# A change to a kernel

A Trainium2 kernel in raw Bass. Each change is traced through the code before it is run; then its result is given, and at the end why.

## The inputs

The reference program's inputs, by name, type and shape:

~~~text
L0_attn_x: float32 [1, 2048, 128]
L0_attn_ln1_w: float32 [128]
L0_attn_mu_r: float32 [128]
L0_attn_mu_k: float32 [128]
L0_attn_mu_v: float32 [128]
L0_attn_mu_w: float32 [128]
L0_attn_mu_g: float32 [128]
L0_attn_Wr: float32 [128, 128]
L0_attn_Wk: float32 [128, 128]
L0_attn_Wv: float32 [128, 128]
L0_attn_Wg: float32 [128, 128]
L0_attn_Wo: float32 [128, 128]
L0_attn_w0: float32 [128]
L0_attn_wA: float32 [128, 64]
L0_attn_wB: float32 [64, 128]
L0_attn_u: float32 [16, 8]
L0_attn_gn_w: float32 [16, 8]
L0_attn_gn_b: float32 [16, 8]
L0_attn_ln2_w: float32 [128]
L0_attn_ffn_w1: float32 [128, 512]
L0_attn_ffn_w2: float32 [512, 128]
L0_ffn_w_switch: float32 [128, 8]
L0_ffn_b_switch: float32 [8]
L0_ffn_w1: float32 [8, 128, 512]
L0_ffn_b1: float32 [8, 512]
L0_ffn_w2: float32 [8, 512, 128]
L0_ffn_b2: float32 [8, 128]
L0_c: float32 [1, 128]
L0_wmod: float32 [128, 768]
L1_attn_in_proj_w: float32 [512, 128]
L1_attn_conv_w: float32 [256, 1, 4]
L1_attn_conv_b: float32 [256]
L1_attn_x_proj_w: float32 [296, 256]
L1_attn_dt_proj_w: float32 [256, 8]
L1_attn_dt_proj_b: float32 [256]
L1_attn_A_log: float32 [256, 16]
L1_attn_D_param: float32 [256]
L1_attn_out_proj_w: float32 [128, 256]
L1_ffn_gate_w: float32 [16, 128]
L1_ffn_expert_bias: float32 [16]
L1_ffn_w_gate: float32 [16, 128, 128]
L1_ffn_w_up: float32 [16, 128, 128]
L1_ffn_w_down: float32 [16, 128, 128]
L1_ffn_shared_gate_w: float32 [128, 128]
L1_ffn_shared_up_w: float32 [128, 128]
L1_ffn_shared_down_w: float32 [128, 128]
L1_c: float32 [1, 128]
L1_wmod: float32 [128, 768]
~~~

## The kernel

This version passes the check below. Parts that the changes do not touch are left out, as marked.

~~~python
import itertools
from contextlib import ExitStack
import concourse.bass as bass
from concourse import mybir
P = 128
T = 2048
N = 512
NCH = T // N
WD_AT = 38600
ARENA_W = WD_AT + 3 * 17 * P
NT = T // P
H, DK = 16, 8
LORA = 64
# ... lines 14 to 19 left out
NS = 16
# ... lines 21 to 27 left out
LAST = NCH - 1
# ... lines 29 to 31 left out
def by_turn(*parts):
    table = {}
    for q, name, i in sorted(itertools.chain(*parts), key=lambda item: item[0]):
        table.setdefault(q, []).append((name, i))
# ... lines 36 to 85 left out
VEC = ["ln1_w", "mu_r", "mu_k", "mu_v", "mu_w", "mu_g", "w0", "u", "gn_w", "gn_b", "ln2_w",
       "c0", "c1", "b_rows", "eps5", "eps6", "two", "one", "x_low", "x_sign", "w_low", "w_sign",
# ... lines 88 to 90 left out
CST = {"head_sum": P, "gn_mean": P, "gn_centre": P, "reduce": 2 * 32, "spread": DK * P}
# ... lines 92 to 98 left out
def columns(widths):
    at, out = 0, {}
    for name, w in widths.items():
# ... lines 102 to 107 left out
    return ([(f"centre{k}", i) for i in range(NCH)] + [(f"var{k}", i) for i in range(NCH)],
            [(f"sq{k}", i) for i in range(NCH)] + each_chunk(f"ln{k}", f"rs{k}"),
            each_chunk(f"norm{k}", f"mod{k}"))
def rmsnorm(k):
    return (each_chunk(f"ms{k}"), [(f"sq{k}", i) for i in range(NCH)] + each_chunk(f"ln{k}", f"rs{k}"),
            each_chunk(f"norm{k}"))
ORDER = [0, 2, 4, 6, 1, 3, 5, 7]
NR = NCH * DK
LAG_R = 9
# ... lines 117 to 122 stand in the diff
           31: [("g_silu", 3)]}
RUK_AT, BONUS_AT, V_LO_AT = {22: 3}, {NR - 1: 3}, {}
for _j in range(LAST):
    _q = _j * DK
    PROJECT_AT.update({_q + max(0, 1 - _j): [("v", _j + 1)], _q + 2: [("lora_a", _j + 1)], _q + 3: [("k", _j + 1)], _q + 4: [("lora_b", _j + 1)],
                       _q + 6: [("r", _j + 1)], _q + 7: [("head_ruk", _j)]})
    COPY_AT.update({_q + 2 - (_j > 0): [("v_copy", _j + 1), ("v_hi", _j + 1)], _q + 3: [("lora_tanh", _j + 1)], _q + 4: [("k_copy", _j + 1)],
                    _q + 5: [("w_exp", _j + 1), ("decay", _j + 1)], _q + 7: [("r_copy", _j + 1)]})
    RUK_AT[_q + 2], BONUS_AT[_q + 7], V_LO_AT[_q + 2 - (_j > 0)] = _j, _j, _j + 1
PROJECT_BANK = {("v", 0): (6, ("lnA", 2)), ("lora_a", 0): (7, ("lnA", 3)), ("k", 0): (4, ("mod_copy", 0)), ("lora_b", 0): (5, ("mod_copy1", 0)), ("r", 0): (0, ("lnB", 0)),
                ("v", 1): (3, ("lnB", 3)), ("v", 2): (3, ("r_copy", 1)), ("v", 3): (3, ("r_copy", 2)),
                ("lora_a", 1): (0, ("r_copy", 0)), ("lora_a", 2): (1, ("lnB", 1)), ("lora_a", 3): (0, ("o", 0)),
                ("g", 0): (3, ("r_copy", 3)), ("g", 1): (3, ("g_silu", 0)), ("g", 2): (3, ("g_silu", 1)), ("g", 3): (3, ("g_silu", 2)), ("head_ruk", 3): (1, ("o", 1))}
for _j in range(LAST):
    PROJECT_BANK.update({("k", _j + 1): (3, ("v_copy", _j + 1)), ("lora_b", _j + 1): (_j % 2, ("lora_tanh", _j + 1)), ("r", _j + 1): (3, ("k_copy", _j + 1)),
                         ("head_ruk", _j): (_j % 2, ("w_exp", _j + 1))})
TAIL_PE = {NR - 1: [("gn_centred", 0)], NR + 1: [("gn_centred", 1), ("gn_var", 0), ("gn_var", 1), ("gn_centred", 2)]}
def kv_aside(q):
    return q < NR and q % DK in (3, 7)
def one(*steps):
    return [(s, 0) for s in steps]
def sequences():
    pe, act, dve, pool = [], [], [], []
    engines = {"pe": pe, "act": act, "dve": dve, "pool": pool}
    def add(to, *parts):
        for part in parts:
            to.extend(part)
# ... lines 150 to 161 stand in the diff
        if kv_aside(q):
            pool.append(kv_name(q))
    for q in range(NR + LAG_R - 1):
        i, k = divmod(q, DK)
        if q < NR:
            pe.append((f"spread{ORDER[k]}", i))
            pe += PROJECT_AT.get(q, [])
            if k == 2:
                act.append(("decay_bank", i))
            if kv_aside(q):
                act.append((f"spread_copy{ORDER[k]}", i))
            for step, j in COPY_AT.get(q, ()):
                act += gates(j) if step == "gn_gates" else [(step, j)]
# ... lines 175 to 180 stand in the diff
                dve.append(("bonus", BONUS_AT[q]))
            pool.append((f"prod{ORDER[k]}", i))
            if q in V_LO_AT:
                pool.append(("v_lo", V_LO_AT[q]))
            if kv_aside(q + KV_AHEAD):
                pool.append(kv_name(q + KV_AHEAD))
            if i and k == DK - 1:
                dve.append(("o", i - 1))
        if q >= LAG_R and (q - LAG_R) % 4 == 0:
# ... lines 190 to 195 left out
    add(pe, [("gn_var", 2), ("gn_centred", 3), ("wo_b", 0), ("gn_var", 3), ("wo", 0)], wo(1), one("msC"), wo(2), [("wo_b", 3), ("msC", 1), ("wo", 3), ("msC", 2), ("msC", 3)])
    add(act, gn_rs(0), gates(LAST), *(gn_rs(i) for i in range(1, NCH)), one("sqC"), rs_c(0), [("sqC", 1)], rs_c(1), [("sqC", 2), ("sqC", 3)], rs_c(2), rs_c(3))
    add(dve, gn_norm(0), [("gn_scaled", 1), ("o", LAST), ("gn_err", 1), ("gn_norm", 1)], gn_norm(2), one("x1"), gn_norm(3), [("x1", 1)], norm_c(0), [("x1", 2), ("x1", 3)],
        *(norm_c(i) for i in range(1, NCH)))
    add(pool, one("gn_gate", "f_w_hi"), [("gn_gate", 1), ("gn_gate", 2)], one("f_w_lo"), [("gn_gate", 3)])
    add(pool, each_chunk("f_x_lo"))
    ln_pe, ln_act, ln_dve = layernorm("D")
    for i in range(NCH + 1):
        if i < NCH:
            pe += [(f"up{f}", i) for f in range(NF)] + ([("centreD", i - 2)] if i >= 2 else [])
            act += [(s, i) for s in ("gelu0", "gelu1", "f_hi0", "gelu2", "f_hi1", "gelu3", "f_hi2", "f_hi3")]
            if i >= 2:
                act.append(("sqD", i - 2))
            pool += [("f_lo0", i), ("f_lo2", i)]
            dve.append(("f_lo1", i))
        if i == NCH:
            pe.append(("varD", 0))
# ... lines 213 to 218 left out
    add(pe, one("router"), [("h_turn", t) for t in range(NT // 2)], one("prefix", "totals"), [("h_turn", t) for t in range(NT // 2, NT)], one("slot_turn"),
        [("dispatch", t) for t in range(SCALE_AT)], one("scale_turn"), [("dispatch", t) for t in range(SCALE_AT, NT)], [("e_up", 0), ("e_up", 1)])
    ln_rs = lambda i: [("lnD", i), ("rsD", i)]
    add(act, ln_rs(0), ln_rs(1), [("sqD", 2), ("sqD", 3)], ln_rs(2), ln_rs(3), [("h_turned", 0), ("h_turned", 1)], one("r_exp"),
        [("h_turned", 2), ("h_turned", 3)], one("slot_row", "scale_row", "buf0"), [("e_relu", 1)])
    add(dve, ln_dve, one(*R_STEPS[:8]), [("h_turned_lo", 0)], one(*R_STEPS[8:]))
    for t in range(NT):
        if t % 4 == 2 and t < NT - 4:
            dve.append(("h_turned_lo", t // 4 + 1))
        dve.append(("onehot", t))
        if t in SCALE_STEPS:
            dve.append((SCALE_STEPS[t], 0))
    add(dve, one("buf1"), [("e_relu", 0)])
# ... lines 232 to 247 left out
    add(act, one("a_exp"), [("sqE", 0)], ln_rs(0), [("sqE", 1), ("modE", 0)], ln_rs(1), xb_copy(0), [("sqE", 2), ("modE", 1)], ln_rs(2), xb_copy(1), [("sqE", 3), ("modE", 2)], ln_rs(3),
        [("modE", 3)], u(0), one("dt_w_hi"), xb_copy(2), raw(0), u(1), xb_copy(3), [("gate0_tanh", 0)], raw(1), u(2), [("gate1_tanh", 0), ("z0_silu", 0)], raw(2),
        [("z1_silu", 0)], u(3), one("bc_mid"), sp(0), sp(1), sp(2), sp(3))
    norm_e = lambda i: [("normE", i)]
    rest = lambda i: [("bc_r1", i), ("dt_parts", i)]
    add(dve, [("kept_x", 0), ("kept_x", 1)], sums(0), places(3), one("xb_zero"), [("kept_x", 2)], sums(1), norm_e(0), [("kept_x", 3)], sums(2), norm_e(1), sums(3), conv(0, 0), norm_e(2), conv(1, 0), norm_e(3),
        conv(0, 1), conv(1, 1), one("dt_w"), conv(0, 2), rest(0), conv(1, 2), conv(0, 3), rest(1), conv(1, 3), one("a_neg", "st_zero"), rest(2), [("dt_hi", LAST), ("dt_parts", LAST)],
# ... lines 255 to 333 left out
def build(nc, X_in, vec_in, core_in, cst_in, wA_in, wmod_in, cstB_in, wB1_in, wB2_in, wC_in, sel_in, wD_in, out):
# ... lines 335 to 349 left out
    with ctx:
# ... lines 351 to 354 left out
        vec_loaded, core_loaded, wmod_loaded, cst_loaded, wa_loaded, cstb_loaded, wb_loaded, wc_loaded, out_stored = map(
            sem, ["vec_loaded", "core_loaded", "wmod_loaded", "cst_loaded", "wa_loaded", "cstb_loaded", "wb_loaded", "wc_loaded", "out_stored"])
# ... lines 357 to 369 left out
        def upto(step, i=0):
            engine, n = count[step, i]
            return finished[engine], n
        def done(step, i=0):
            engine, n = count[step, i]
            assert order[engine].pop(0) == (step, i), (step, i)
            return finished[engine], 1
# ... lines 377 to 386 left out
        core = sb("core", [P, core_n])
# ... lines 388 to 394 left out
        ABASE = sb("abase", [P, DI * NS])
        with nc.sbuf_tensor("arena", [P, WD_AT], f32) as ARENA:
# ... lines 397 to 404 left out
        def col(name):
            k = VEC.index(name)
            return vec[:, k:k + 1]
# ... lines 408 to 412 left out
        def C(name, part=slice(None)):
            a, w = cst_at[name]
            return cst[part, a:a + w]
        def W(name, part=slice(None)):
            a, w = wa_at[name]
            return wA[part, a:a + w]
# ... lines 419 to 426 left out
        S = area(0, DK * SV).rearrange("p (v t) -> p v t", v=DK)
        H1 = wC[:, 0:T + 1]
        M0 = area(2 * 2052, T)
        at = DK * SV
        HLN, M2, K, R, DEC, V, G = (area(at + j * T, T) for j in range(7))
        at += 7 * T
        PR = area(at, 8 * N).rearrange("p (s t) -> p s t", s=8)
        v_parts = over_arena("v_parts", WD_AT, 2 * T, f32r).rearrange("p (s t) -> p s t", s=2)
        KVX = over_arena("kv_aside", WD_AT + 2 * T, 2 * N, f32).rearrange("p (s t) -> p s t", s=2)
        WP = over_arena("folded", WD_AT + 2 * T + 2 * N, 4 * P + LORA, f32)
        wp_at = {name: (k * P, wa_at[w][1]) for k, (name, w) in enumerate((n, MIXED[n][0]) for n in ("v", "k", "r", "g", "lora_a"))}
        TA = over_arena("lora_tanh", WD_AT + 2 * T + 2 * N + 4 * P + LORA, N, f32)
        T1, T2, T3 = K, R, DEC
# ... lines 440 to 448 left out
        spread_r = over_arena("spread_r", at + wa_n + cst_at["spread"][0], DK * P, f32r)
# ... lines 450 to 536 left out
        def ch(buf, i, off=0):
            return buf[:, i * N + off:(i + 1) * N + off]
        def half(h, i, rows=P):
            return ps[0:rows, (4 * h + i) * N:(4 * h + i + 1) * N]
        def bank(b, lo=0, hi=P):
            return ps[lo:hi, b * N:(b + 1) * N]
# ... lines 543 to 551 left out
        def _(sp):
# ... lines 553 to 558 left out
            sp.dma_start(cst, cst_in).then_inc(cst_loaded, 16)
            sp.dma_start(wA, wA_in).then_inc(wa_loaded, 16)
# ... lines 561 to 624 left out
        def _(pe):
# ... lines 626 to 643 left out
                last.then_inc(*done(f"mod{layer}"))
            sweep("msB", CORE_("mean"), T2, 0, ["sqB", "normA"])
            def project(name, i):
                b, freed = PROJECT_BANK[name, i]
                pe.wait_ge(*upto(*freed))
                if name == "lora_b":
                    pe.wait_ge(*upto("lora_tanh", i))
                    mm(bank(b), W("wB", slice(0, LORA)), TA[0:LORA], start=True, stop=True).then_inc(*done("lora_b", i))
                elif name == "head_ruk":
# ... lines 653 to 661 stand in the diff
            for name in ("v", "lora_a", "k", "lora_b"):
                project(name, 0)
            def gn_centred(i):
                pe.wait_ge(*upto("o", i))
                pe.wait_ge(*column("scan{}", NR - NCH + i))
                mm(half(1, i), C("gn_centre"), ch(O, i), start=True, stop=True).then_inc(*done("gn_centred", i))
            def gn_var(i):
                pe.wait_ge(*upto("gn_sq", i))
                pe.wait_ge(*(upto("g_silu", LAST) if i == 0 else column("scan{}", NR - 1) if i == 2 else upto("o", LAST - 1 + i // 2)))
                mm(bank(VAR_BANK[i]), C("gn_mean"), ch(T1, i), start=True, stop=True).then_inc(*done("gn_var", i))
            def wo_b(i):
                pe.wait_ge(*upto("gn_b_gate", i))
                pe.wait_ge(*upto("gn_scaled", i))
                mm(half(1, i), W("Wo"), ch(V, i), start=True, stop=False).then_inc(*done("wo_b", i))
            def wo(i):
                pe.wait_ge(*upto("gn_gate", i))
                mm(half(1, i), W("Wo"), ch(O, i), start=False, stop=True).then_inc(*done("wo", i))
            def ms_c(i):
                pe.wait_ge(*upto("sqC", i))
                pe.wait_ge(*upto("gn_norm", i))
                mm(bank(VAR_BANK[i]), CORE_("mean"), ch(T2, i), start=True, stop=True).then_inc(*done("msC", i))
            tail = {"gn_centred": gn_centred, "gn_var": gn_var}
            pe.wait_ge(cst_loaded, 16)
            pe.wait_ge(*upto("spread_r"))
            for q in range(NR + LAG_R - 1):
                i, v = q // DK, ORDER[q % DK]
                if q < NR:
                    if q >= 4:
                        pe.wait_ge(*column("spread_copy{}" if kv_aside(q - 4) else "scan{}", q - 4))
                    else:
                        pe.wait_ge(*upto(("k_copy", "w_exp", "v_copy", "lora_tanh")[q]))
                    for part, ready in enumerate(("v_hi", "v_lo")):
                        pe.wait_ge(*upto(ready, i))
                        last = mm(bank(4 + q % 4), spread_r[:, v * P:(v + 1) * P], ch(v_parts[:, part, :], i), start=(part == 0), stop=(part == 1))
                    last.then_inc(*done(f"spread{v}", i))
# ... lines 697 to 1039 left out
        def _(act):
            A = nc.scalar.activation
            def square_of(step, src, dst, waits, i):
                for w in waits:
                    act.wait_ge(*upto(w, i))
                A(ch(dst, i), src, ACT.Square).then_inc(*done(step, i))
            def square(step, src, dst, waits):
                for i in range(NCH):
                    square_of(step, src(i), dst, waits, i)
            def rsqrt_of(k, h, buf, eps, waits, i):
                for w in waits:
                    act.wait_ge(*upto(w, i))
                A(ch(buf, i), half(h, i), ACT.Ln, bias=eps).then_inc(*done(f"ln{k}", i))
                act.wait_ge(*upto(f"ln{k}", i))
                A(ch(buf, i), ch(buf, i), ACT.Exp, scale=-0.5).then_inc(*done(f"rs{k}", i))
            def rsqrt(k, h, buf, eps, waits):
                for i in range(NCH):
                    rsqrt_of(k, h, buf, eps, waits, i)
            def evict(step, h, dst, func, waits, rows=P, scale=1.0):
                for i in range(NCH):
                    for w in waits:
                        act.wait_ge(*upto(w, i))
                    A(ch(dst, i)[0:rows], half(h, i, rows), func, scale=scale).then_inc(*done(step, i))
            nc.scalar.preload_act_table_set("natural_log_exp_and_others")
            act.wait_ge(vec_loaded, 16)
# ... lines 1065 to 1076 stand in the diff
                act.wait_ge(*upto("v_lo", i))
                A(ch(V, i), ch(G, i), ACT.Copy, scale=col("gn_b")).then_inc(*done("gn_b_gate", i))
                act.wait_ge(*upto("gn_b_gate", i))
                A(ch(G, i), ch(G, i), ACT.Copy, scale=col("gn_w")).then_inc(*done("gn_w_gate", i))
            def projected(name, i):
                return bank(PROJECT_BANK[name, i][0])
            def copy_of(step, name, dst, i, func=ACT.Copy):
# ... lines 1084 to 1091 stand in the diff
                    act.wait_ge(*upto("lora_b", i - 1))
                A(TA[0:LORA], projected("lora_a", i)[0:LORA], ACT.Tanh).then_inc(*done("lora_tanh", i))
            def w_exp(i):
                act.wait_ge(*upto("lora_b", i))
                A(ch(DEC, i), projected("lora_b", i), ACT.Exp, bias=col("w0")).then_inc(*done("w_exp", i))
            def decay(i):
                act.wait_ge(*upto("w_exp", i))
# ... lines 1099 to 1112 stand in the diff
                    if i:
                        act.wait_ge(*upto(f"scan{ORDER[-1]}", i - 1))
                    else:
                        act.wait_ge(*upto("lnB", 2))
                    act.wait_ge(*upto("decay", i))
                    A(bank(2), ch(DEC, i), ACT.Copy).then_inc(*done("decay_bank", i))
                if kv_aside(q):
                    act.wait_ge(*upto(f"spread{v}", i))
                    if q >= 2 * KV_AHEAD:
                        act.wait_ge(*column("scan{}", q - 2 * KV_AHEAD))
                    A(KVX[:, (q // KV_AHEAD) % 2, :], bank(4 + q % 4), ACT.Copy).then_inc(*done(f"spread_copy{v}", i))
                if q == SILU_FROM:
                    nc.scalar.preload_act_table_set("silu_and_others")
                for step, j in COPY_AT.get(q, ()):
                    column_work[step](j)
            nc.scalar.preload_act_table_set("natural_log_exp_and_others")
            def gn_rsqrt(i):
                square_of("gn_sq", half(1, i), T1, ["gn_centred"], i)
                act.wait_ge(*upto("gn_var", i))
                A(ch(T1, i), bank(VAR_BANK[i]), ACT.Ln, bias=col("eps5")).then_inc(*done("gn_ln", i))
                act.wait_ge(*upto("gn_ln", i))
                A(ch(T1, i), ch(T1, i), ACT.Exp, scale=-0.5).then_inc(*done("gn_rs", i))
                act.wait_ge(*upto("gn_rs", i))
                A(ch(T3, i), ch(T1, i), ACT.Square).then_inc(*done("gn_rs2", i))
            def sq_c(i):
                square_of("sqC", ch(HLN, i), T2, ["x1"], i)
            def rsqrt_c(i):
                b = bank(VAR_BANK[i])
                act.wait_ge(*upto("msC", i))
                A(b, b, ACT.Ln, bias=col("eps6")).then_inc(*done("lnC", i))
                act.wait_ge(*upto("lnC", i))
                A(b, b, ACT.Exp, scale=-0.5).then_inc(*done("rsC", i))
# ... lines 1145 to 1156 left out
            nc.scalar.preload_act_table_set("gelu_and_others")
# ... lines 1158 to 1162 left out
            def f_hi(f, i):
# ... lines 1164 to 1166 left out
                A(f_parts[0][:, f, :], GEL[:, f, :], ACT.Copy).then_inc(*done(f"f_hi{f}", i))
            for i in range(NCH):
# ... lines 1169 to 1173 left out
                if i >= 2:
                    square_of("sqD", half(0, i - 2), TB, ["centreD"], i - 2)
            nc.scalar.preload_act_table_set("natural_log_exp_and_others")
            rsqrt_of("D", 1, TB, col("eps5"), ["varD"], 0)
            rsqrt_of("D", 1, TB, col("eps5"), ["varD"], 1)
            square_of("sqD", half(0, 2), TB, ["centreD"], 2)
            square_of("sqD", half(0, 3), TB, ["centreD"], 3)
            for i in range(2, NCH):
                rsqrt_of("D", 1, TB, col("eps5"), ["varD"], i)
            def h_turned(q):
                act.wait_ge(*upto("h_turn", 4 * q + 3))
                A(ch(HT[:, 0, :], q), half(1, q), ACT.Copy).then_inc(*done("h_turned", q))
# ... lines 1186 to 1188 left out
            A(small(1), small(0), ACT.Exp).then_inc(*done("r_exp"))
# ... lines 1190 to 1192 left out
            A(TOKEN_ROW[0], bank(1, 0, NT)[:, 2 * P:3 * P], ACT.Copy).then_inc(*done("slot_row"))
            act.wait_ge(*upto("scale_turn"))
            A(TOKEN_ROW[1], bank(2, 0, NT)[:, 2 * P:3 * P], ACT.Copy).then_inc(*done("scale_row"))
            act.wait_ge(*upto("dispatch", NT - 1))
            A(BUF[:, 0:N], bank(0), ACT.Copy).then_inc(*done("buf0"))
# ... lines 1198 to 1205 left out
            for e in range(E0):
                act.wait_ge(*upto("y_sum", e))
                A(YB[:, 0, e, :], Y32[:, e % 2, :], ACT.Copy).then_inc(*done("y_hi", e))
# ... lines 1209 to 1213 left out
            def xb_copy(i):
                for c in range(DI):
                    act.wait_ge(*upto(f"xb{c}", i))
                    A(XBP[:, c, i * N + 3:(i + 1) * N + 3], half(1 - c, i), ACT.Copy).then_inc(*done(f"xb{c}_copy", i))
                    A(half(1 - c, i), half(1 - c, i), ACT.Identity, scale=col(f"cw{c}_{KC - 1}"), bias=col(f"cb{c}")).then_inc(*done(f"xb{c}_scaled", i))
            def mod_e(i):
                act.wait_ge(*upto("normE", i))
                A(ch(HC, i), ch(HC, i), ACT.Identity, scale=modcol(1, CA), bias=modcol(1, SA)).then_inc(*done("modE", i))
            a0 = VEC.index("A0_0")
            A(ABASE[:], vec[:, a0:a0 + DI * NS], ACT.Exp).then_inc(*done("a_exp"))
# ... lines 1224 to 1234 left out
            def proj_out(i):
                act.wait_ge(*upto("bc", i))
                A(ch(BC, i), half(1, i, BC3), ACT.Copy, scale=col("b_rows")[0:BC3]).then_inc(*done("bc_hi", i))
                A(ch(DT_HI, i), half(1, i)[DT3], ACT.Copy, scale=col("x_sign")[DT3]).then_inc(*done("dt_hi", i))
# ... lines 1239 to 1245 left out
            def bc_mid(i):
                act.wait_ge(*upto("bc_r1", i))
                A(ch(BC, i)[0:64], ch(R1, i)[0:64], ACT.Copy).then_inc(*done("bc_mid", i))
            def gate_tanh(c, i):
                act.wait_ge(*upto(f"gate{c}", i))
                A(ch(DTG[:, c, :], i), half(c, 0) if i == 0 else bank(2 + c), ACT.Tanh, scale=0.5).then_inc(*done(f"gate{c}_tanh", i))
                if i:
                    act.wait_ge(*upto(f"gate{c}_tanh", i))
                    A(ch(DTG[:, c, :], i), ch(DTG[:, c, :], i), ACT.Identity, bias=col("two")).then_inc(*done(f"gate{c}_two", i))
            def softplus(i):
                for c in range(DI):
                    act.wait_ge(*upto(f"dt{c}", i))
                    A(step_size(c, i), dt_bank(c, i), ACT.Softplus, bias=col(f"dt_b{c}")).then_inc(*done(f"sp_{c}", i))
            def z_parts(c, i):
                act.wait_ge(*upto(f"z{c}", i))
                A(ZT[c, i], bank(2 + c), ACT.Tanh, scale=0.5).then_inc(*done(f"z{c}_tanh", i))
                A(ch(Z[:, c, :], i), bank(2 + c), ACT.Copy, scale=0.5).then_inc(*done(f"z{c}_half", i))
                act.wait_ge(*upto(f"z{c}_tanh", i))
                A(ZT[c, i], ZT[c, i], ACT.Identity, bias=col("one")).then_inc(*done(f"z{c}_one", i))
            u(0)
            act.wait_ge(wc_loaded, 32)
            A(DT_WHI, WC_("dtp")[DT3], ACT.Copy, scale=col("w_sign")[DT3]).then_inc(*done("dt_w_hi"))
# ... lines 1268 to 1287 left out
            def rs_f(i):
# ... lines 1289 to 1291 left out
                A(ch(TF, i), bank(2 * (i % 2)), ACT.Ln, bias=col("eps5")).then_inc(*done("lnF", i))
                act.wait_ge(*upto("lnF", i))
                A(ch(TF, i), ch(TF, i), ACT.Exp, scale=-0.5).then_inc(*done("rsF", i))
                if i == NCH - 1:
                    nc.scalar.preload_act_table_set("silu_and_others")
            def y_copy(i):
                for c in range(DI):
                    act.wait_ge(*upto(f"y{NS - 1}_{c}", i))
                    A(ch(U[:, c, :], i), bank(c + 2 * (i % 2)), ACT.Copy).then_inc(*done(f"y_copy_{c}", i))
            def gam(i):
                act.wait_ge(*upto("m_out", i))
                A(GAM(i), bank(2 * (i % 2)), ACT.Copy, scale=modcol(1, GA)).then_inc(*done("gam", i))
            def mod_f(i):
                act.wait_ge(*upto("normF", i))
                A(ch(HD, i), ch(HD, i), ACT.Identity, scale=modcol(1, CB), bias=modcol(1, SB_)).then_inc(*done("modF", i))
            def g_act(i):
                act.wait_ge(*upto("g_router", i))
                if i < LAST:
                    A(scores(i, 0), scores(i, 1), ACT.Exp, scale=-1.0).then_inc(*done("g_act", i))
                    act.wait_ge(*upto("g_act", i))
                    A(scores(i, 1), scores(i, 0), ACT.Identity, bias=col("one")).then_inc(*done("g_one", i))
                else:
                    A(scores(i, 0), scores(i, 1), ACT.Tanh, scale=0.5).then_inc(*done("g_act", i))
            def x_hi(i):
                act.wait_ge(*upto("modF", i))
                A(ch(x_parts[:, 0, :], i), ch(HD, i), ACT.Copy).then_inc(*done("x_hi", i))
            act.wait_ge(*upto("a_neg"))
            def decays(q):
# ... lines 1320 to 1323 left out
                for c in range(DI):
# ... lines 1325 to 1328 left out
                    A(bank(6 + c), ch(DTG[:, c, :], i), ACT.Exp,
                      scale=ABASE[:, c * NS + n:c * NS + n + 1]).then_inc(*done(f"dec{n}_{c}", i))
                if q in MID_AT:
                    bc_mid(MID_AT[q])
            def split(k):
# ... lines 1334 to 1336 left out
                A(w_parts[0][:, wd_part(k), :], raw_part(k), ACT.Copy).then_inc(*done("w_hi", k))
            def turned(i):
# ... lines 1339 to 1341 left out
                A(WT[i], bank(TURN_BANK[i], 0, E1), ACT.Copy).then_inc(*done("g_turned", i))
# ... lines 1343 to 1351 left out
            def gate_copy(m):
# ... lines 1353 to 1357 left out
                A(GATED[k], bank(5), ACT.Copy).then_inc(*done(f"hg_copy{e}", i))
# ... lines 1359 to 1363 left out
            nc.scalar.preload_act_table_set("silu_and_others")
            def h_hi(q):
# ... lines 1366 to 1371 left out
                A(H_HI[q % H_PARTS], HW[q % H_RING], ACT.Copy).then_inc(*done(f"h_hi{e}", i))
# ... lines 1373 to 1389 left out
        def _(dve):
            tt, ts, stt = nc.vector.tensor_tensor, nc.vector.tensor_scalar, nc.vector.scalar_tensor_tensor
            red = nc.vector.tensor_reduce
            dve.wait_ge(*upto("c_exp"))
            ts(mtmp[:, 2:4], mtmp[:, 0:2], 1.0, None, ALU.add).then_inc(*done("c_one"))
# ... lines 1395 to 1397 left out
            tt(mtmp[:, 4:6], mtmp[:, 0:2], vec[:, VEC.index("c0"):VEC.index("c1") + 1], ALU.mult).then_inc(*done("c_silu"))
            nc.vector.memset(S[:, :, 0:1], 0.0).then_inc(*done("s_zero"))
            def norm_of(k, h, dst, buf, layer, scale, shift, i):
                dve.wait_ge(*upto(f"rs{k}", i))
                tt(ch(dst, i), half(h, i), ch(buf, i), ALU.mult).then_inc(*done(f"norm{k}", i))
                dve.wait_ge(*upto(f"norm{k}", i))
                ts(ch(dst, i), ch(dst, i), modcol(layer, scale), modcol(layer, shift), ALU.mult, ALU.add).then_inc(*done(f"mod{k}", i))
            def norm(k, h, dst, buf, layer, scale, shift):
                for i in range(NCH):
                    norm_of(k, h, dst, buf, layer, scale, shift, i)
            def norm_a(i):
                dve.wait_ge(*upto("rsA", i))
                tt(ch(HLN, i), half(0, i), ch(T1, i), ALU.mult).then_inc(*done("normA", i))
            def mod_a(i):
                dve.wait_ge(*upto("normA", i))
                ts(ch(HLN, i), ch(HLN, i), modcol(0, CA), modcol(0, SA), ALU.mult, ALU.add).then_inc(*done("modA", i))
            m3 = mod[:].rearrange("p (k s) -> p k s", s=3)
            g3, a3, s3 = (mtmp[:, 8 + 4 * k:12 + 4 * k] for k in range(3))
# ... lines 1416 to 1418 left out
            def mod_plus(layer, copied, plus_one):
                dve.wait_ge(*upto(copied))
                ts(m3[:, 2 * layer:2 * layer + 2, 1], m3[:, 2 * layer:2 * layer + 2, 1], 1.0, None, ALU.add).then_inc(*done(plus_one))
            norm_a(0)
            norm_a(1)
            mod_copy(0, "mod_copy")
            mod_plus(0, "mod_copy", "mod_ca")
            dve.wait_ge(*upto("mod_ca"))
            mod_a(0)
            mod_a(1)
# ... lines 1429 to 1442 stand in the diff
            dve.wait_ge(*upto("mod_abs"))
            ts(a3, a3, GATE_FLOOR, None, ALU.max).then_inc(*done("mod_floor"))
# ... lines 1445 to 1450 stand in the diff
                stt(ch(M2, i), ch(R, i), col("u"), ch(K, i), ALU.mult, ALU.mult).then_inc(*done("ruk", i))
            def bonus(i):
                dve.wait_ge(*upto("head_ruk", i))
                tt(ch(BONUS, i), bank(PROJECT_BANK["head_ruk", i][0]), ch(V, i), ALU.mult).then_inc(*done("bonus", i))
            def kv(q):
                i, v = q // DK, ORDER[q % DK]
                dve.wait_ge(*upto(f"spread{v}", i))
                if q % DK == 0:
                    dve.wait_ge(*upto("k_copy", i))
                tt(bank(4 + q % 4), bank(4 + q % 4), ch(K, i), ALU.mult).then_inc(*done(f"kv{v}", i))
            def o(i):
# ... lines 1462 to 1467 stand in the diff
                    kv(q + 1)
                if kv_aside(q):
                    dve.wait_ge(*upto("decay_bank", i))
                if q % DK == 0:
                    dve.wait_ge(*upto("decay", i))
# ... lines 1473 to 1478 stand in the diff
                    bonus(BONUS_AT[q])
                if i and q % DK == DK - 1:
                    o(i - 1)
            def gn_scaled(i):
                dve.wait_ge(*upto("gn_rs", i))
                stt(ch(O, i), half(1, i), -0.5, ch(T1, i), ALU.mult, ALU.mult).then_inc(*done("gn_scaled", i))
            def gn_norm(i):
                b = bank(VAR_BANK[i])
                dve.wait_ge(*upto("gn_rs2", i))
                stt(b, b, EPS_GN, ch(T3, i), ALU.add, ALU.mult).then_inc(*done("gn_err", i))
                dve.wait_ge(*upto("gn_err", i))
                stt(ch(O, i), b, -3.0, ch(O, i), ALU.add, ALU.mult).then_inc(*done("gn_norm", i))
            def x1(i):
                dve.wait_ge(*upto("wo", i))
                tt(ch(HLN, i), half(1, i), ch(HLN, i), ALU.add).then_inc(*done("x1", i))
            def norm_c(i):
                b = bank(VAR_BANK[i])
                dve.wait_ge(*upto("rsC", i))
                stt(ch(M0, i), ch(HLN, i), col("ln2_w"), b, ALU.mult, ALU.mult).then_inc(*done("normC", i))
                stt(ch(f_x_parts[:, 0, :], i), ch(HLN, i), col("ln2_w"), b, ALU.mult, ALU.mult).then_inc(*done("f_x_hi", i))
# ... lines 1499 to 1514 left out
            def f_lo(f, i):
# ... lines 1516 to 1518 left out
                tt(f_parts[1][:, f, :], GEL[:, f, :], f_parts[0][:, f, :].bitcast(f32), ALU.subtract).then_inc(*done(f"f_lo{f}", i))
            for i in range(NCH + 1):
                if i < NCH:
                    f_lo(1, i)
                if i:
                    b = half(0, i - 1)
                    dve.wait_ge(*upto("down3", i - 1))
                    tt(b, b, ch(HLN, i - 1), ALU.add).then_inc(*done("ffn_sum", i - 1))
# ... lines 1527 to 1529 left out
                    stt(ch(X, i - 1), b, modcol(0, GA), ch(X, i - 1), ALU.mult, ALU.add).then_inc(*done("x_attn", i - 1))
# ... lines 1531 to 1545 left out
            step("r_logit", tt, flat(0), ps[:, 0:NT * E0], CB_("b_switch"), ALU.add, waits=[("router",)])
            step("r_max", red, MX, L_, AX, ALU.max)
            step("r_hit", tt, RK_, L_, bcast(MX, E0), ALU.is_equal)
            step("r_rank", tt, flat(4), flat(4), CB_("rank"), ALU.mult)
            step("r_best", red, BEST, RK_, AX, ALU.max)
            step("r_oh", tt, OH_, CB_("rank").rearrange("p (t e) -> p t e", e=E0), bcast(BEST, E0), ALU.is_equal)
            step("r_shift", tt, L_, L_, bcast(MX, E0), ALU.subtract)
            step("r_base", ts, BASE, BEST, -float(CAP), float(E0 * CAP), ALU.mult, ALU.add)
            def h_turned_lo(i):
                dve.wait_ge(*upto("h_turned", i))
                tt(ch(HT[:, 1, :], i), half(1, i), ch(HT[:, 0, :], i).bitcast(f32), ALU.subtract).then_inc(*done("h_turned_lo", i))
            h_turned_lo(0)
            step("r_cum", nc.vector.tensor_tensor_scan, flat(5), CB_("seg"), bank(2)[:, 0:P], 0.0, ALU.mult, ALU.add, waits=[("totals",)])
            step("r_pos", tt, RK_, bank(1)[:, 0:P].rearrange("p (t e) -> p t e", e=E0), flat(5).rearrange("p (e t) -> p t e", e=E0), ALU.add)
            step("r_own", tt, RK_, RK_, OH_, ALU.mult)
# ... lines 1561 to 1577 left out
            for t in range(NT):
# ... lines 1579 to 1582 left out
                ts(OH1[:, t % 2, :], CB_("iota"), SLOT[:, t:t + 1], None, ALU.is_equal).then_inc(*done("onehot", t))
# ... lines 1584 to 1594 left out
            def place(e, i):
# ... lines 1596 to 1598 left out
                ts(place_of(i)[:, e, :], ch(SLB, i), CB_("iota_p")[:, e:e + 1], None, ALU.is_equal).then_inc(*done(f"place{e}", i))
            e_relu(0)
            for e in range(E0):
                for j in range(3):
                    if j == 2:
# ... lines 1604 to 1606 left out
                        tt(Y32[:, e % 2, :], bank(2 + e % 2)[:, 0:P], CB_("b2")[:, e * P:(e + 1) * P], ALU.add).then_inc(*done("y_sum", e))
# ... lines 1608 to 1611 left out
                tt(YB[:, 1, e, :], Y32[:, e % 2, :], YB[:, 0, e, :].bitcast(f32), ALU.subtract).then_inc(*done("y_lo", e))
            def kept_x(i):
                dve.wait_ge(slots_loaded[i], 16)
                stt(ch(HB, i), ch(SLB, i), 0.5, ch(HB, i), ALU.is_lt, ALU.mult).then_inc(*done("kept_x", i))
            def moe_sums(i):
                dve.wait_ge(*upto("kept_x", i))
                dve.wait_ge(*upto(f"combine{E0 - 1}", i))
                tt(ch(HB, i), half(0, i), ch(HB, i), ALU.add).then_inc(*done("moe_sum", i))
                dve.wait_ge(*upto("moe_sum", i))
                dve.wait_ge(scales_loaded[i], 16)
                stt(ch(HB, i), ch(HB, i), modcol(0, GB), ch(SCB, i), ALU.mult, ALU.mult).then_inc(*done("moe_scaled", i))
            def norm_e(i):
                dve.wait_ge(*upto("rsE", i))
                tt(ch(HC, i), half(1, i), ch(TE, i), ALU.mult).then_inc(*done("normE", i))
            def bc_r1(i):
                dve.wait_ge(*upto("bc_hi", i))
                tt(ch(R1, i)[0:BC3], half(1, i, BC3), ch(BC, i), ALU.subtract).then_inc(*done("bc_r1", i))
            def dt_parts(i):
                dve.wait_ge(*upto("dt_hi", i))
                stt(ch(DT_X, i), half(1, i)[DT3], col("x_low")[DT3], ch(DT_HI, i), ALU.mult, ALU.subtract).then_inc(*done("dt_parts", i))
            def rest(i):
                bc_r1(i)
                dt_parts(i)
# ... lines 1635 to 1662 left out
            stt(DT_W, WC_("dtp")[DT3], col("w_low")[DT3], DT_WHI, ALU.mult, ALU.subtract).then_inc(*done("dt_w"))
# ... lines 1664 to 1670 left out
            ts(ABASE[:], ABASE[:], -0.5, None, ALU.mult).then_inc(*done("a_neg"))
# ... lines 1672 to 1674 left out
            ts(ch(DT_HI, LAST), half(1, LAST)[DT3], col("x_sign")[DT3], None, ALU.mult).then_inc(*done("dt_hi", LAST))
            dt_parts(LAST)
            for c in range(DI):
                dve.wait_ge(*upto(f"sp_{c}", 0))
                stt(ch(DTG[:, c, :], 0), ch(DTG[:, c, :], 0), 2.0, step_size(c, 0), ALU.add, ALU.mult).then_inc(*done(f"dtg_{c}", 0))
            ts(ch(BC, LAST), half(1, LAST, BC3), col("b_rows")[0:BC3], None, ALU.mult).then_inc(*done("bc_hi", LAST))
# ... lines 1681 to 1691 left out
            def x_mamba(i):
                dve.wait_ge(*upto("m_out", i))
                stt(ch(X, i), bank(2 * (i % 2)), modcol(1, GA), ch(X, i), ALU.mult, ALU.add).then_inc(*done("x_mamba", i))
            def norm_f(i):
                dve.wait_ge(*upto("rsF", i))
                tt(ch(HD, i), bank(2 * (i % 2) + 1), ch(TF, i), ALU.mult).then_inc(*done("normF", i))
            def gated(i):
                for c in range(DI):
                    dve.wait_ge(*upto(f"y{NS - 1}_{c}", i))
                    tt(ch(U[:, c, :], i), bank(c + 2 * (i % 2)), ch(Z[:, c, :], i), ALU.mult).then_inc(*done(f"gated_{c}", i))
# ... lines 1702 to 1717 left out
            def gate_score(i):
# ... lines 1719 to 1721 left out
                else:
                    dve.wait_ge(*upto("g_act", i))
                    ts(scores(i, 0), scores(i, 0), 0.5, 0.5, ALU.mult, ALU.add).then_inc(*done("g_half", i))
            def gate_top(i):
                dve.wait_ge(*upto("g_score" if i < LAST else "g_half", i))
                tt(SELECT(i), scores(i, 0), WC_("g_bias"), ALU.add).then_inc(*done("g_sel", i))
# ... lines 1728 to 1734 left out
            def gate_weight(i):
                total, inverse = gate_bank(i, 224, 228), INVERSE(i)
                dve.wait_ge(*upto(f"g_taken{NT // NCH - 1}", i))
                stt(scores(i, 2), LEFT(i), TAKEN, scores(i, 0), ALU.is_equal, ALU.mult).then_inc(*done("g_pick", i))
# ... lines 1739 to 1743 left out
                stt(WEIGHT(i).rearrange("p (t e) -> p t e", e=E1), scores3(i, 2), ROUTE_SCALE, bcast(inverse, E1), ALU.mult, ALU.mult).then_inc(*done("g_w", i))
# ... lines 1745 to 1754 left out
            def x_out(i):
                dve.wait_ge(*upto(f"hd{E1}", i))
                dve.wait_ge(*upto("x_mamba", i))
                stt(ch(X, i), bank(hd_bank(i)), modcol(1, GB), ch(X, i), ALU.mult, ALU.add).then_inc(*done("x_out", i))
            for q in range(TURNS):
# ... lines 1760 to 1767 left out
                tt(bank(6 + k) if e < E1 else HW[q % H_RING], bank(6 + k), gate, ALU.mult).then_inc(*done(f"hh{e}", i))
                if e < E1:
                    dve.wait_ge(*upto(f"hh{e}", i))
                    r = i * E1 + e
                    dve.wait_ge(row_loaded[r % W_SLOTS], 16 * (r // W_SLOTS + 1))
                    tt(HW[q % H_RING], bank(6 + k), ROW[r % W_SLOTS], ALU.mult).then_inc(*done(f"hw{e}", i))
                if i and e == LAG_E + 1:
                    x_out(i - 1)
            x_out(NCH - 1)
        @block.gpsimd
# ... lines 1778 to 1796 stand in the diff
                kv = KVX[:, (q // KV_AHEAD) % 2, :]
                mul(kv, kv, ch(K, i)).then_inc(*done(f"kv{v}", i))
            for q in range(KV_AHEAD):
                if kv_aside(q):
                    kv_product(q)
            for q in range(NR):
                i, v = q // DK, ORDER[q % DK]
                pool.wait_ge(*upto(f"scan{v}", i))
                if q >= 8:
                    pool.wait_ge(*column("reduce{}", q - 8))
# ... lines 1807 to 1809 left out
                if q in V_LO_AT:
                    v_lo(V_LO_AT[q])
# ... lines 1812 to 1815 left out
            def gn_gate(i):
                pool.wait_ge(*upto("gn_norm", i))
                pool.wait_ge(*upto("gn_w_gate", i))
                mul(ch(O, i), ch(O, i), ch(G, i)).then_inc(*done("gn_gate", i))
# ... lines 1820 to 1825 left out
            nc.gpsimd.tensor_tensor(f_w_parts[:, 1, :], w, f_w_parts[:, 0, :].bitcast(f32), ALU.subtract).then_inc(*done("f_w_lo"))
            gn_gate(3)
            for i in range(NCH):
                pool.wait_ge(*upto("f_x_hi", i))
                pool.wait_ge(*upto("normC", i))
                nc.gpsimd.tensor_tensor(ch(f_x_parts[:, 1, :], i), ch(M0, i), ch(f_x_parts[:, 0, :], i).bitcast(f32), ALU.subtract).then_inc(*done("f_x_lo", i))
            for i in range(NCH):
                for f in (0, 2):
# ... lines 1834 to 1836 left out
                    nc.gpsimd.tensor_tensor(f_parts[1][:, f, :], GEL[:, f, :], f_parts[0][:, f, :].bitcast(f32), ALU.subtract).then_inc(*done(f"f_lo{f}", i))
# ... lines 1838 to 1840 left out
            def bc_lo(i):
                pool.wait_ge(*upto("bc_mid", i))
                nc.gpsimd.tensor_tensor(ch(BC, i)[0:32], ch(R1, i)[0:32], ch(BC, i)[0:32], ALU.subtract).then_inc(*done("bc_lo", i))
# ... lines 1844 to 1872 left out
            def x_lo(i):
                pool.wait_ge(*upto("x_hi", i))
                nc.gpsimd.tensor_tensor(ch(x_parts[:, 1, :], i), ch(HD, i), ch(x_parts[:, 0, :], i).bitcast(f32), ALU.subtract).then_inc(*done("x_lo", i))
            def split(k):
                pool.wait_ge(*upto("w_hi", k))
                nc.gpsimd.tensor_tensor(w_parts[1][:, wd_part(k), :], raw_part(k), w_parts[0][:, wd_part(k), :].bitcast(f32),
                                        ALU.subtract).then_inc(*done("w_lo", k))
# ... lines 1880 to 1902 left out
            for q in range(TURNS):
# ... lines 1904 to 1910 left out
                nc.gpsimd.tensor_tensor(H_LO[q % H_PARTS], HW[q % H_RING], H_HI[q % H_PARTS].bitcast(f32),
                                        ALU.subtract).then_inc(*done(f"h_lo{e}", i))
        assert not any(order.values()), {k: v[:3] for k, v in order.items()}
def kernel(**inputs):
# ... lines 1915 to 1948 left out
    for c in range(DI):
        part = slice(c * P, (c + 1) * P)
# ... lines 1951 to 1954 left out
    for name, part in ("x", 1), ("w", 2):
# ... lines 1956 to 1963 left out
    spread = np.zeros((P, DK, P), np.float32)
# ... lines 1965 to 1972 left out
    core = np.concatenate([c[n].astype(np.float32) for n in CORE], 1)
# ... lines 1974 to 1989 left out
    for name, v in arrays.items():
        arrays[name] = v = np.ascontiguousarray(v)
        aps.append(nc.dram_tensor(f"in_{name}", v.shape, mybir.dt.from_np(v.dtype), kind="ExternalInput").ap())
# ... lines 1993 to 1996 left out
~~~

## The check

Each version is built for the chip and then run in the instruction-level simulator with its race detector on. The run must end, and the outputs must be finite and agree with the reference within bounds. A version can fail by a data race, a semaphore race, a deadlock, NaN or inf, wrong values, a read of memory that it has not written, or a refusal by the build. The simulator fills memory that was never written with NaN and refuses most reads of bytes that still belong to an earlier tile.

## Change 1, to the kernel above

~~~diff
--- before.py
+++ after.py
@@ -117,6 +117,7 @@
 KV_AHEAD = 4
 VAR_BANK = (3, 0, 2, 1)
 SILU_FROM = 24
+FIRST_MIX = {"v": 0, "lora_a": 1, "k": 2}
 MIXED = {"v": ("Wv", "mu_v"), "lora_a": ("wA", "mu_w"), "k": ("Wk", "mu_k"), "r": ("Wr", "mu_r"), "g": ("Wg", "mu_g")}
 PROJECT_AT = {0: [("r", 0)], 1: [("v", 1)], 24: [("g", 0)], 26: [("g", 1)], 27: [("head_ruk", 3)], 28: [("g", 2)], 30: [("g", 3)]}
 COPY_AT = {1: [("r_copy", 0)], 25: [("g_silu", 0)], 26: [("gn_gates", 0)], 27: [("g_silu", 1)], 28: [("gn_gates", 1)], 29: [("g_silu", 2)], 30: [("gn_gates", 2)],
@@ -150,12 +151,12 @@
     ln_pe, ln_act, ln_dve = layernorm("A")
     rm_pe, rm_act, rm_dve = rmsnorm("B")
     add(pe, ln_pe, one("mod0", "mod1"), rm_pe, one("v", "lora_a", "k", "lora_b"))
-    add(act, one("c_exp"), ln_act, rm_act[:3], rm_act[NCH:NCH + 2], rm_act[3:4], rm_act[NCH + 2:NCH + 6], one("v_copy", "v_hi"), rm_act[NCH + 6:],
-        one("lora_tanh", "k_copy", "w_exp", "decay"))
+    add(act, one("c_exp"), ln_act, rm_act[:LAST], [("lnB", 0), ("rsB", 0), ("lnB", 1), ("rsB", 1), ("lnB", 2), ("lnB", 3)], one("v_hi", "lora_tanh", "k_copy"), [("rsB", 2)],
+        one("w_exp", "decay", "v_copy"), [("rsB", 3)])
     add(dve, one("c_one", "c_recip", "c_silu", "s_zero", "normA"), [("normA", 1)], one("mod_copy", "mod_ca", "modA"), [("modA", 1), ("normA", 2), ("modA", 2), ("normA", 3), ("modA", 3)],
-        one("mod_copy1"), rm_dve, one("mod_ca1", "mod_sign", "mod_sign2", "mod_abs", "mod_floor", "mod_gate"))
-    add(pool, one("h1_zero"), *(one(f"fold_{name}", f"rest_{name}") for name in MIXED), one("spread_r", "v_lo"))
-    dve.append(("kv0", 0))
+        [("sqB", 3)], one("mod_copy1", "mod_ca1", "mod_sign", "normB", "xx", "mix_v", "mix_lora_a", "mix_k"), [("normB", 1)], one("mod_sign2", "mod_abs", "mod_floor", "mod_gate", "v_lo"))
+    add(pool, one("h1_zero", "spread_r", *(f"fold_{name}" for name in MIXED), "rest_r", "rest_g", *(f"rest_{name}" for name in FIRST_MIX)))
+    dve += [("kv0", 0), ("normB", 2)]
     kv_name = lambda q: (f"kv{ORDER[q % DK]}", q // DK)
     gates = lambda i: [("gn_b_gate", i), ("gn_w_gate", i)]
     for q in range(KV_AHEAD):
@@ -175,6 +176,8 @@
             if q + 1 < NR and not kv_aside(q + 1):
                 dve.append(kv_name(q + 1))
             dve.append((f"scan{ORDER[k]}", i))
+            if q == 1:
+                dve.append(("normB", 3))
             if q in RUK_AT:
                 dve.append(("ruk", RUK_AT[q]))
             if q in BONUS_AT:
@@ -653,9 +656,13 @@
                     pe.wait_ge(*upto("ruk", i))
                     mm(bank(b), C("head_sum"), ch(M2, i), start=True, stop=True).then_inc(*done("head_ruk", i))
                 else:
+                    a, w = wp_at[name]
+                    if i == 0 and name in FIRST_MIX:
+                        pe.wait_ge(*upto(f"mix_{name}"))
+                        mm(bank(b)[0:w], W(MIXED[name][0]), ch(G, FIRST_MIX[name]), start=True, stop=True).then_inc(*done(name, i))
+                        return
                     pe.wait_ge(*upto("normB", i))
                     pe.wait_ge(*upto(f"rest_{name}"))
-                    a, w = wp_at[name]
                     mm(bank(b)[0:w], W(MIXED[name][0]), ch(H1, i, 1), start=True, stop=False)
                     mm(bank(b)[0:w], WP[:, a:a + w], ch(H1, i), start=False, stop=True).then_inc(*done(name, i))
             pe.wait_ge(*upto("h1_zero"))
@@ -1065,12 +1072,20 @@
             A(mtmp[:, 0:2], vec[:, VEC.index("c0"):VEC.index("c1") + 1], ACT.Exp, scale=-1.0).then_inc(*done("c_exp"))
             square("sqA", lambda i: half(0, i), T1, ["centreA"])
             rsqrt("A", 1, T1, col("eps5"), ["varA"])
-            for i in range(NCH - 1):
+            def ln_b(i):
+                act.wait_ge(*upto("msB", i))
+                A(ch(T2, i), half(0, i), ACT.Ln, bias=col("eps6")).then_inc(*done("lnB", i))
+            def rs_b(i):
+                act.wait_ge(*upto("lnB", i))
+                A(ch(T2, i), ch(T2, i), ACT.Exp, scale=-0.5).then_inc(*done("rsB", i))
+            for i in range(LAST):
                 square_of("sqB", ch(HLN, i), T2, ["modA"], i)
-            rsqrt_of("B", 0, T2, col("eps6"), ["msB"], 0)
-            square_of("sqB", ch(HLN, LAST), T2, ["modA"], LAST)
-            for i in range(1, LAST):
-                rsqrt_of("B", 0, T2, col("eps6"), ["msB"], i)
+            for i in range(2):
+                ln_b(i)
+                rs_b(i)
+            ln_b(2)
+            ln_b(LAST)
+            nc.scalar.preload_act_table_set("exp_and_others")
             def gn_gates(i):
                 act.wait_ge(*upto("g_silu", i))
                 act.wait_ge(*upto("bonus", i))
@@ -1084,8 +1099,8 @@
                 act.wait_ge(*upto(name, i))
                 A(ch(dst, i), projected(name, i), func).then_inc(*done(step, i))
             def v_hi(i):
-                act.wait_ge(*upto("v_copy", i))
-                A(ch(v_parts[:, 0, :], i), ch(V, i), ACT.Copy).then_inc(*done("v_hi", i))
+                act.wait_ge(*upto("v_copy" if i else "v", i))
+                A(ch(v_parts[:, 0, :], i), ch(V, i) if i else projected("v", 0), ACT.Copy).then_inc(*done("v_hi", i))
             def lora_tanh(i):
                 act.wait_ge(*upto("lora_a", i))
                 if i:
@@ -1099,14 +1114,14 @@
                 A(ch(DEC, i), ch(DEC, i), ACT.Exp, scale=-1.0).then_inc(*done("decay", i))
             column_work = {"v_copy": lambda i: copy_of("v_copy", "v", V, i), "k_copy": lambda i: copy_of("k_copy", "k", K, i), "r_copy": lambda i: copy_of("r_copy", "r", R, i),
                            "g_silu": lambda i: copy_of("g_silu", "g", G, i, ACT.Silu), "v_hi": v_hi, "lora_tanh": lora_tanh, "w_exp": w_exp, "decay": decay, "gn_gates": gn_gates}
-            copy_of("v_copy", "v", V, 0)
             v_hi(0)
-            rsqrt_of("B", 0, T2, col("eps6"), ["msB"], LAST)
-            nc.scalar.preload_act_table_set("exp_and_others")
             lora_tanh(0)
             copy_of("k_copy", "k", K, 0)
+            rs_b(2)
             w_exp(0)
             decay(0)
+            copy_of("v_copy", "v", V, 0)
+            rs_b(LAST)
             for q in range(NR):
                 i, v = q // DK, ORDER[q % DK]
                 if q % DK == 2:
@@ -1429,14 +1444,21 @@
             for i in (2, 3):
                 norm_a(i)
                 mod_a(i)
+            tt(ch(T2, LAST), ch(HLN, LAST), ch(HLN, LAST), ALU.mult).then_inc(*done("sqB", LAST))
             mod_copy(1, "mod_copy1")
+            mod_plus(1, "mod_copy1", "mod_ca1")
+            ts(g3, m3[:, :, 2], 0.0, None, ALU.is_ge).then_inc(*done("mod_sign"))
             def norm_b(i):
                 dve.wait_ge(*upto("rsB", i))
                 stt(ch(H1, i, 1), ch(HLN, i), col("ln1_w"), ch(T2, i), ALU.mult, ALU.mult).then_inc(*done("normB", i))
-            for i in range(NCH):
-                norm_b(i)
-            mod_plus(1, "mod_copy1", "mod_ca1")
-            ts(g3, m3[:, :, 2], 0.0, None, ALU.is_ge).then_inc(*done("mod_sign"))
+            norm_b(0)
+            dve.wait_ge(*upto("h1_zero"))
+            dve.wait_ge(*upto("normB"))
+            tt(ch(G, LAST), ch(H1, 0), ch(H1, 0, 1), ALU.subtract).then_inc(*done("xx"))
+            dve.wait_ge(*upto("xx"))
+            for name, part in FIRST_MIX.items():
+                stt(ch(G, part), ch(G, LAST), col(MIXED[name][1]), ch(H1, 0, 1), ALU.mult, ALU.add).then_inc(*done(f"mix_{name}"))
+            norm_b(1)
             dve.wait_ge(*upto("mod_sign"))
             ts(s3, g3, 2.0, -1.0, ALU.mult, ALU.add).then_inc(*done("mod_sign2"))
             stt(a3, m3[:, :, 2], -1.0, m3[:, :, 2], ALU.mult, ALU.max).then_inc(*done("mod_abs"))
@@ -1445,6 +1467,8 @@
             dve.wait_ge(*upto("mod_floor"))
             tt(m3[:, :, 2], s3, a3, ALU.mult).then_inc(*done("mod_gate"))
             dve.wait_ge(*upto("mod_gate"))
+            dve.wait_ge(*upto("v_hi"))
+            tt(ch(v_parts[:, 1, :], 0), bank(PROJECT_BANK["v", 0][0]), ch(v_parts[:, 0, :], 0).bitcast(f32), ALU.subtract).then_inc(*done("v_lo"))
             def ruk(i):
                 dve.wait_ge(*upto("r_copy", i))
                 dve.wait_ge(*upto("k_copy", i))
@@ -1462,6 +1486,7 @@
                 dve.wait_ge(*upto(f"reduce{ORDER[-1]}", i))
                 tt(ch(O, i), bank(i % 2), ch(BONUS, i), ALU.add).then_inc(*done("o", i))
             kv(0)
+            norm_b(2)
             for q in range(NR):
                 i, v = q // DK, ORDER[q % DK]
                 if q + 1 < NR and not kv_aside(q + 1):
@@ -1473,6 +1498,8 @@
                 dve.wait_ge(*upto(f"kv{v}", i))
                 nc.vector.tensor_tensor_scan(S[:, v, i * N + 1:(i + 1) * N + 1], *((bank(2), KVX[:, (q // KV_AHEAD) % 2, :]) if kv_aside(q) else (ch(DEC, i), bank(4 + q % 4))),
                                              S[:, v, i * N:i * N + 1], ALU.mult, ALU.add).then_inc(*done(f"scan{v}", i))
+                if q == 1:
+                    norm_b(LAST)
                 if q in RUK_AT:
                     ruk(RUK_AT[q])
                 if q in BONUS_AT:
@@ -1778,19 +1805,26 @@
         def _(pool):
             mul = lambda o, a, b: nc.gpsimd.tensor_tensor(o, a, b, ALU.mult)
             nc.gpsimd.memset(H1[:, 0:1], 0.0).then_inc(*done("h1_zero"))
+            pool.wait_ge(cst_loaded, 16)
+            nc.gpsimd.tensor_scalar(spread_r, C("spread"), 1.0, None, ALU.mult).then_inc(*done("spread_r"))
             pool.wait_ge(vec_loaded, 16)
             pool.wait_ge(wa_loaded, 16)
             for name, (w, mu) in MIXED.items():
                 a, n = wp_at[name]
                 nc.gpsimd.tensor_scalar(WP[:, a:a + n], W(w), col(mu), None, ALU.mult).then_inc(*done(f"fold_{name}"))
+            def rest(name):
+                a, n = wp_at[name]
+                w = W(MIXED[name][0])
                 pool.wait_ge(*upto(f"fold_{name}"))
-                nc.gpsimd.tensor_tensor(W(w), W(w), WP[:, a:a + n], ALU.subtract).then_inc(*done(f"rest_{name}"))
-            pool.wait_ge(cst_loaded, 16)
-            nc.gpsimd.tensor_scalar(spread_r, C("spread"), 1.0, None, ALU.mult).then_inc(*done("spread_r"))
+                nc.gpsimd.tensor_tensor(w, w, WP[:, a:a + n], ALU.subtract).then_inc(*done(f"rest_{name}"))
+            rest("r")
+            rest("g")
+            pool.wait_ge(*upto("k"))
+            for name in FIRST_MIX:
+                rest(name)
             def v_lo(i):
                 pool.wait_ge(*upto("v_hi", i))
                 nc.gpsimd.tensor_tensor(ch(v_parts[:, 1, :], i), ch(V, i), ch(v_parts[:, 0, :], i).bitcast(f32), ALU.subtract).then_inc(*done("v_lo", i))
-            v_lo(0)
             def kv_product(q):
                 i, v = q // DK, ORDER[q % DK]
                 pool.wait_ge(*upto(f"spread_copy{v}", i))
~~~

### Trace

1. Hunks in order.
 - Constants: `FIRST_MIX = {"v": 0, "lora_a": 1, "k": 2}`.
 - `sequences()`: new ACT, DVE and Pool order; `sqB 3` and `v_lo 0` move to DVE, `normB 3` follows the scan of q = 1.
 - PE `project`: chunk 0 of v, lora_a and k becomes one matmul of `W(...)` with a chunk of G, waiting on `mix_*`.
 - ACT head: `ln_b` and `rs_b` split; `sqB` on ACT only for chunks 0 to 2; the table preload moves.
 - `v_hi(0)` reads bank 6 directly; `v_copy 0` moves after `decay`.
 - DVE: `sqB 3`, `xx`, three mixes, `v_lo 0` and the moved `normB`.
 - Pool: `spread_r` first, five folds, then rests, with v, lora_a and k after `upto("k")`.

2. Does each `done` pop the name that the order lists hold? ACT lists sqB 0-2, lnB0, rsB0, lnB1, rsB1, lnB2, lnB3, v_hi, lora_tanh, k_copy, rsB2, w_exp, decay, v_copy, rsB3. The code issues exactly these. DVE lists modA3, sqB3, mod_copy1, mod_ca1, mod_sign, normB0, xx, mix_v, mix_lora_a, mix_k, normB1, mod_sign2, mod_abs, mod_floor, mod_gate, v_lo, kv0, normB2. The code agrees, and `normB 3` comes after the second scan in both. Pool: h1_zero, spread_r, five folds, rest r, g, v, lora_a, k; these agree. No assertion fires.

3. Is there a wait cycle? `rest_v` waits on PE `k` 0, which needs `mix_k`, which needs `xx`, which needs `normB 0`, which needs `rsB 0`. None of these needs a rest. PE sweeps msB 0-3 before `v`; msB 3 needs DVE `sqB 3`, which comes before `normB 0` on DVE. ACT `ln_b(LAST)` needs msB 3, already reachable. DVE `v_lo` waits on `v_hi`, which needs PE `v`, which needs `mix_v`, earlier on DVE. `norm_b(2)` needs rsB2, behind k_copy, whose sources are earlier DVE mixes. PE `r` 0 at q = 0 needs rest_r and normB 0. PE `v` 1 at q = 1 needs normB 1 and rest_v. `norm_b(LAST)` at q = 1 needs rsB3, after w_exp, decay and v_copy; w_exp needs lora_b 0, issued before the q loop. No cycle is found.

4. Do the operands of the new mixes arrive in time? `xx` reads H1 column 0 (Pool memset) and columns 1 to 512 (`normB 0`). The lines `dve.wait_ge(*upto("h1_zero"))` and `dve.wait_ge(*upto("normB"))` cover both. The mixes read G chunk 3 after `dve.wait_ge(*upto("xx"))` and write G chunks 0, 1, 2. The value is x + mu*(prev - x), the same algebra as the unfolded weights; W is still unmodified because `rest_v` waits for `k`. That closes the values.

5. Now the moved square. The removed ACT form was `square_of("sqB", ch(HLN, LAST), T2, ["modA"], LAST)`, which carried a wait on modA 3. The replacement is `tt(ch(T2, LAST), ch(HLN, LAST), ch(HLN, LAST), ALU.mult)`. The instruction in front of it comes from the last trip of `for i in (2, 3)`: `mod_a(3)` waits for normA 3, then `ts(ch(HLN, i), ch(HLN, i), ...)` writes HLN columns 1536 to 2047 and increments for modA 3. Does any wait stand between? The hunk is contiguous: `mod_a(i)`, then `tt(...)`. The wait inside `mod_a` is for normA 3, one increment short of modA 3. Nothing orders the write of HLN chunk 3 before its read.

6. Could DVE queue order cover step 5? In-order issue is not completion. The Trainium skill, on VectorE's DRAIN, states that it does not make a same-engine read after write safe: a following op was measured reading the last columns of the previous output stale, and a semaphore or one intervening op removes that. Here there is neither. The rest of this kernel waits at such places: `dve.wait_ge(*upto("normA", i))` before `mod_a`, and `dve.wait_ge(*upto("xx"))`. The suspicion stands as an unordered access to HLN chunk 3, present on every schedule.

7. PE weights. In the old code, PE reached `W("Wv")` after `rest_v`, whose Pool chain held `pool.wait_ge(wa_loaded, 16)`. The new branch waits only on `mix_v`; that chain holds HLN, vec and `h1_zero`, and `h1_zero` is issued before Pool waits on the load. Nothing printed orders the wA DMA before this matmul. PE's lines 626 to 643 are left out and could hold such a wait, so this is a second suspicion and not proved.

8. Besides `v_hi` 0, bank 6 has two readers: DVE `v_lo 0` after v_hi, and ACT `copy_of("v_copy", ..., 0)` after decay. Neither waits on the other. The Trainium skill's PSUM page counts a read against a read from two engines in one bank and quadrant as a collision, so overlap is possible on some timings. PE's next write of bank 6 is at q = 2; it waits on `v_copy` and on `v_lo` 0, which closes the write side.

9. Remaining buffers. T2 is R: `r_copy 0` writes chunk 0 after PE `r` 0, which waited on normB 0; later chunks are guarded in the same way by normB i. T1 is K: `k_copy 0` follows mix_k, far behind normA 0. Bank 0 for `r` 0 is freed by lnB 0, bank 2 for decay_bank by lnB 2, bank 3 for `v` 1 by lnB 3. `mod_sign` reads gate columns after `mod_plus` waited for mod_copy1, and `mod_plus` writes only index 1, not 2. `v_lo` has one PSUM input and one SBUF input, which is legal for VectorE.

10. Weighing. The algebra, orders and liveness hold. The missing wait on modA 3 before the DVE square is certain and earliest in program order. The wA read and the bank 6 overlap come later and are of the same class. The forecast is that the race detector reports a data race, first on HLN chunk 3 between `modA 3` and `sqB 3`.

Verdict before the run: it fails with a data race (chance of passing: 5 in 100).

### Result

The version failed with a data race.

~~~text
RaceCondition: Single-core race (core 0)
READ(arena) without proper synchronization with prior op WRITE(arena) which is DVE instruction #14, but this READ is only synchronized with DVE instructions through #13.
Prior Instruction I-4354 : DVE TensorScalarPtr wait:S[dve_done]>=13 out=[dt.float32@arena_set+17928:[[38600, 128], [1, 512]]] in=[dt.float32@arena_set+17928:[[38600, 128], [1, 512]], dt.float32@mod_set+1:[[12, 128], [1, 1]], dt.float32@mod_set:[[12, 128], [1, 1]]] op0=AluOpType.mult reverse0=False op1=AluOpType.add reverse1=False apply_transpose=False is_tensor_scalar_addr=False is_scalar_tensor_tensor=False is_tensor_tensor_scan=False negate_second_output=False  update:S[dve_done]++1
Current Instruction I-4355 : DVE TensorTensor out=[dt.float32@arena_set+24072:[[38600, 128], [1, 512]]] in=[dt.float32@arena_set+17928:[[38600, 128], [1, 512]], dt.float32@arena_set+17928:[[38600, 128], [1, 512]]] op=AluOpType.mult  update:S[dve_done]++1
~~~

## Trying a fix

Step 5 found it: I-4354 is `modA` 3, DVE instruction #14, and I-4355 is `sqB` 3, synchronized only through #13, both at arena+17928. A wait before the square supplies the order. Steps 7 and 8 name two further unordered places, mended with it.

~~~diff
--- before.py
+++ after.py
@@ -659,4 +659,5 @@
                     a, w = wp_at[name]
                     if i == 0 and name in FIRST_MIX:
+                        pe.wait_ge(wa_loaded, 16)
                         pe.wait_ge(*upto(f"mix_{name}"))
                         mm(bank(b)[0:w], W(MIXED[name][0]), ch(G, FIRST_MIX[name]), start=True, stop=True).then_inc(*done(name, i))
@@ -1121,4 +1122,5 @@
             w_exp(0)
             decay(0)
+            act.wait_ge(*upto("v_lo"))
             copy_of("v_copy", "v", V, 0)
             rs_b(LAST)
@@ -1445,4 +1447,5 @@
                 norm_a(i)
                 mod_a(i)
+            dve.wait_ge(*upto("modA", LAST))
             tt(ch(T2, LAST), ch(HLN, LAST), ch(HLN, LAST), ALU.mult).then_inc(*done("sqB", LAST))
             mod_copy(1, "mod_copy1")
~~~

The DVE wait reaches 14 before the square reads HLN chunk 3. PE now waits for the weight load itself, and ACT `v_copy` 0 reads bank 6 only after DVE `v_lo` 0. That last wait closes no cycle: `v_lo` needs only `v_hi` and DVE work whose ACT sources, such as `rsB` 1, come before `v_copy`. No count or order list changes. The remaining risk is a reuse of arena or PSUM in left-out lines that the first race hid. Chance of passing: 83 in 100.

The patched version passed the check.

The run confirms that the three added waits pass together and close no wait cycle; it was not made on a chip. The `modA` 3 wait cures the reported fault, and no hunk was tested alone. "two further unordered places" overstates step 7, which left its place unproved because PE lines are left out. The `v_lo` wait gives up the overlap of `v_lo` 0 with `v_copy` 0 and the `rsB` 3 behind it.

## Why change 1 failed

The deciding rule: issue order on DVE does not make a same-engine read after write safe, as the Trainium skill's VectorE page and the message show; for the race detector the reader needs a wait that covers the writer's increment, or an explicit drain. Before the change, `square_of(..., ["modA"], LAST)` on ACT held that wait.

The chip result is unclear. The skill's measurements are of a `[P,1]` scalar and of a tail copy; this full-width read reaches the last columns late.

The trace in hindsight. The forecast before the first run was right. Step 5 decided it, with the right pair and the right missing increment, and step 6 gave the rule; both hold. Of steps 5, 7 and 8, the failing run confirms step 5 only. Steps 7 and 8 were not reached by the reported run. Step 7 rested in part on left-out PE lines and stays unproved; the patched version adds `pe.wait_ge(wa_loaded, 16)`, so it has no such gap. Step 8's two unordered readers of bank 6 do stand in the failing code; the patched version orders them with `act.wait_ge(*upto("v_lo"))`. Whether the checker would have reported either was not run.

To carry over. When an instruction moves from one engine to another, carry over each wait that its helper held, unless an earlier wait on the new engine already covers it. Queue order does not replace such a wait: where an earlier instruction on the same VectorE queue writes its input, that writer must be covered by a wait or an explicit drain before the read.
